# A change to a kernel

A Trainium2 kernel in raw Bass. Each change is traced through the code before it is run; then its result is given, and at the end why.

## The inputs

The reference program's inputs, by name, type and shape:

~~~text
L0_attn_x: float32 [2, 2048, 256]
L0_attn_ln1_g: float32 [256]
L0_attn_ln1_b: float32 [256]
L0_attn_in_proj_w: float32 [256, 1024]
L0_attn_conv_w: float32 [512, 1, 4]
L0_attn_conv_b: float32 [512]
L0_attn_x_proj_w: float32 [512, 48]
L0_attn_dt_proj_w: float32 [16, 512]
L0_attn_dt_proj_b: float32 [512]
L0_attn_A_log: float32 [512, 16]
L0_attn_D: float32 [512]
L0_attn_out_proj_w: float32 [512, 256]
L0_attn_ln2_g: float32 [256]
L0_attn_ln2_b: float32 [256]
L0_attn_ffn_w1: float32 [256, 1024]
L0_attn_ffn_b1: float32 [1024]
L0_attn_ffn_w2: float32 [1024, 256]
L0_attn_ffn_b2: float32 [256]
L0_ffn_w_gate: float32 [704, 256]
L0_ffn_w_up: float32 [704, 256]
L0_ffn_w_down: float32 [256, 704]
L1_attn_in_proj_weight: float32 [768, 256]
L1_attn_in_proj_bias: float32 [768]
L1_attn_out_proj_weight: float32 [256, 256]
L1_attn_out_proj_bias: float32 [256]
L1_ffn_qweights: int32 [6, 256, 256]
L1_ffn_scales: float32 [6, 256, 16]
L1_ffn_biases: float32 [6, 256]
L1_ffn_lora_a: float32 [6, 32, 256]
L1_ffn_lora_b: float32 [6, 256, 32]
L1_ffn_ln_gamma: float32 [3, 256]
L1_ffn_ln_beta: float32 [3, 256]
~~~

## The kernel

This version passes the check below. Parts that the changes do not touch are left out, as marked.

~~~python
from contextlib import ExitStack
import numpy as np
import concourse.bass as bass
from concourse import mybir
from concourse.alu_op_type import AluOpType as ALU
F32 = mybir.dt.float32
F32R = mybir.dt.float32r
I32 = mybir.dt.int32
ACT = mybir.ActivationFunctionType
AX = mybir.AxisListType
P = 128
B, L, D = 2, 2048, 256
TC = 128
NC = L // TC
TOK = B * TC
DI, NS, RK, NTAP = 512, 16, 16, 4
DG = DI // P
KD = D // P
FF = 1024
FG = FF // P
IQ = 704
IH = IQ // 2
# ... lines 23 to 25 left out
GR = 88
NGP = IQ // GR
# ... lines 28 to 46 stand in the diff
         + [(f"hqT{_k}", "act") for _k in range(3)] + [("dn", "act")],
}
OWN = {"A": -1, "B": -1, "C": -2, "M": 0, "F": 1}
# ... lines 50 to 62 stand in the diff
         ("M", "hqT0"), ("M", "hqT1"), ("M", "hqT2")],
    11: [("M", "dn"), ("F", "dt0"), ("F", "dt1")],
# ... lines 65 to 70 left out
def there(chunk):
    return 0 <= chunk < NC
def place_of(group, name):
    names = [n for n, _ in USES[group]]
    at = names.index(name)
    who = USES[group][at][1]
    return at + 1, who, sum(w == who for _, w in USES[group][:at + 1])
def count(group, who=None):
    return sum(who is None or w == who for _, w in USES[group])
ORDER = [(_c + OWN[_g], _g, _n) for _c in PERIODS for _s in range(NS) for _g, _n in PE_SLOT.get(_s, [])
         if there(_c + OWN[_g])]
BANK = {_key: _k % NBANK for _k, _key in enumerate(ORDER)}
# ... lines 83 to 89 stand in the diff
    op_stats=5, x1_stats=5, b0_stats=5, b1_stats=5, b2_stats=5,
    op_rstd=1, x1_rstd=1, b0_rstd=1, b1_rstd=1, b2_rstd=1, xht_ready=1, h_ready=1,
# ... lines 92 to 94 left out
for _g in USES:
# ... lines 96 to 98 left out
def value(chunk, name, k):
    return (chunk + 1) * PER[name] + k
def program(nc, x, ln1_g, ln1_b, in_proj_w, conv_w, conv_b, x_proj_w, dt_proj_w, dt_proj_b, A_log, Dskip,
            out_proj_w, ln2_g, ln2_b, ffn_w1, ffn_b1, ffn_w2, ffn_b2, w_gate, w_up, w_down,
            qkv_w, qkv_b, ao_w, ao_b, qweights, scales, biases, lora_a, lora_b, ln_gamma, ln_beta, out):
    ctx = ExitStack()
    with ctx:
        def sb(name, shape, dt=F32, stack=ctx):
# ... lines 107 to 114 stand in the diff
        w_out = sb("w_out", [P, DG, D])
        w_f1 = sb("w_f1", [P, KD, FF])
        w_f2 = sb("w_f2", [P, FG, D])
        w_g = sb("w_g", [P, KD, IQ])
        w_u = sb("w_u", [P, KD, IQ])
        w_d = sb("w_d", [P, IK, D])
        w_qkv = sb("w_qkv", [P, KD, QKV])
# ... lines 122 to 128 stand in the diff
        bf1 = sb("bf1", [P, FG])
        g1c, b1c = sb("g1c", [P, KD]), sb("b1c", [P, KD])
        g2c, b2c = sb("g2c", [P, KD]), sb("b2c", [P, KD])
        lgc, lbc = sb("lgc", [P, 3, KD]), sb("lbc", [P, 3, KD])
        aneg = sb("aneg", [P, DG, NS])
        ident = sb("ident", [P, P])
# ... lines 135 to 141 stand in the diff
        c_load, c_done, c_prep, c_pe, c_ev, c_pool = (
            sem(n) for n in ("const_loaded", "const_ready", "prep_dve", "prep_pe", "prep_evac", "prep_pool"))
        p_act = sem("prep_act")
        def fp4_dve_scale(v, src, rows, nb, amax, scl, rcp, done, wait):
            v.tensor_reduce(out=amax, in_=src, op=ALU.max, axis=AX.X, apply_absolute_value=True).then_inc(*done)
            wait()
            v.tensor_scalar(scl, amax, 1.0 / 6.0, 1e-12, ALU.mult, ALU.max).then_inc(*done)
# ... lines 149 to 152 left out
        with ExitStack() as pre:
# ... lines 154 to 159 left out
            sc_raw = sb("sc_raw", [P, NLIN * KD, D // QB], F32, pre)
            la_raw = sb("la_raw", [LR, NLIN, D], F32, pre)
# ... lines 162 to 175 stand in the diff
                (w_dt[64:80, :], dt_proj_w),
# ... lines 177 to 186 stand in the diff
                (bf1[:, :], ffn_b1.rearrange("(k p) -> p k", p=P)),
# ... lines 188 to 229 left out
            with nc.Block() as block:
# ... lines 231 to 256 left out
                def _(dve):
# ... lines 258 to 283 left out
                    v.tensor_tensor(lv, lv, sc_raw[:, :, :].rearrange("p i s -> p (i s)")[:, :, None]
                                    .to_broadcast([P, NLIN * KD * D // QB, QB]), ALU.mult).then_inc(c_prep, 1)
                    wait_prep()
                    dve.wait_ge(p_act, 1)
                    v.tensor_scalar(aneg[:, :, :], aneg[:, :, :], -1.0, None, ALU.mult).then_inc(c_prep, 1)
# ... lines 289 to 297 stand in the diff
                @block.scalar
# ... lines 299 to 310 left out
                def _(pe):
# ... lines 312 to 314 left out
                    for n, (dst, parts) in enumerate(turns):
                        if n >= NBANK:
                            pe.wait_ge(c_ev, n - NBANK + 1)
                        for src, rows, cols, at in parts:
                            last = nc.tensor.transpose(bank[n % NBANK][0:cols, at:at + rows], src,
# ... lines 320 to 323 left out
                    for n, (i, k) in enumerate(folds):
# ... lines 325 to 331 left out
                        nc.tensor.matmul(dst[:, 0:D], la_raw[:, i, k * P:(k + 1) * P], lb_t[:, i, :],
                                         start=False, stop=True, skip_group_check=True).then_inc(c_pe, 1)
        x_t = sb("x_t", [P, B, D])
        xn = [sb(f"xn{p}", [P, B, D]) for p in range(2)]
        xhf = sb("xhf", [P, B, D])
# ... lines 337 to 343 stand in the diff
        bc = [sb(f"bc{p}", [64, TOK], F32R) for p in range(2)]
        dtl = sb("dtl", [80, TOK])
        decay = [sb(f"decay{k}", [P, DG * B, SEG]) for k in range(4)]
        drive = [sb(f"drive{k}", [P, DG * B, SEG]) for k in range(2)]
        bc_sb = [sb(f"bc_sb{k}", [P, TOK]) for k in range(2)]
# ... lines 349 to 356 stand in the diff
        lin = sb("lin", [P, B, QKV])
        flat = lin[:, :, :].rearrange("p j n -> p (j n)")
# ... lines 359 to 362 left out
        s1 = sb("s1", [P, B, D])
# ... lines 364 to 370 left out
        prod = hq_t[:, 0:2, :]
# ... lines 372 to 374 left out
        def filled(group, chunk, name):
            return S["pe_" + group], value(chunk, "pe_" + group, place_of(group, name)[0])
        def emptied(group, chunk, name):
            _, who, k = place_of(group, name)
            return S[f"{who}_{group}"], value(chunk, f"{who}_{group}", k)
        def dense(group, chunk, name):
            return bank[BANK[chunk, group, name]]
        def spread(chunk, n):
            return bc_ps[(chunk * NS + n) % NSPREAD]
        def fl(buf):
            return buf[:, :, :].rearrange("p j d -> p (j d)")
        def pe_body(pe, c):
# ... lines 387 to 392 left out
            def turn(dst, pieces, group):
                for n, src in enumerate(pieces):
                    rows = src.shape[1]
                    last = t.transpose(dst[0:rows, n * P:(n + 1) * P], src, ident[:, :])
                last.then_inc(S["pe_" + group], 1)
            def token_blocks(buf):
                return [buf[:, j, k * P:(k + 1) * P] for k in range(KD) for j in range(B)]
            def tokens(dst, lhs, rhs, kp, group, row=None):
                for j in range(B):
                    for k in range(kp):
                        last = t.matmul(dst[:, j * D:(j + 1) * D], lhs(k, j), rhs(k),
                                        start=(k == 0 and j == 0), stop=(row is None and k == kp - 1),
                                        skip_group_check=True)
                if row is not None:
                    last = t.matmul(dst[:, 0:B * D], ident[0:NROW, row:row + 1].to_broadcast([NROW, P]),
                                    b_rows[:, None, :].to_broadcast([NROW, B, D]), start=False, stop=True,
                                    skip_group_check=True)
                last.then_inc(S["pe_" + group], 1)
# ... lines 411 to 419 stand in the diff
                elif name[:2] == "f1":
                    m = int(name[2])
                    dst = dense("A", tc, name)
                    pe.wait_ge(*emptied("A", tc, "u2T"))
                    for a in range(2):
                        for k in range(KD):
                            last = t.matmul(dst[:, a * TOK:(a + 1) * TOK],
                                            w_f1[:, k, (2 * m + a) * P:(2 * m + a + 1) * P], op_a[:, k, :],
                                            start=(k == 0 and a == 0), stop=(k == KD - 1), skip_group_check=True)
# ... lines 429 to 435 stand in the diff
                    pe.wait_ge(S["h_ready"], value(tc, "h_ready", 1))
                    turn(dst, token_blocks(h[q]), "B")
                elif name == "b0a":
                    pe.wait_ge(*emptied("B", tc, "xn1T"))
                    tokens(dst, tile_of(op_b), lambda k: w_l[:, 0, k, :], KD, "B", 0)
                elif name[:3] == "qkv":
# ... lines 442 to 457 stand in the diff
                elif name == "h1T":
                    pe.wait_ge(*emptied("B", tc, "b0b"))
# ... lines 460 to 469 stand in the diff
                    pe.wait_ge(*emptied("B", uc, "b1a"))
# ... lines 471 to 517 stand in the diff
                else:
                    m = int(name[2])
                    pe.wait_ge(S["xp_split"], value(fc, "xp_split", 1))
                    for a in range(2):
                        last = t.matmul(dst[:, a * TOK:(a + 1) * TOK],
# ... lines 523 to 525 left out
            def mid_use(name):
# ... lines 527 to 530 left out
                elif name[:3] == "hqT":
                    m = int(name[3])
                    pe.wait_ge(S["quant_pool"], value(c, "quant_pool", 6))
                    for a in range(2):
                        k = 2 * m + a
                        rows = P if k < IK - 1 else IL
                        for j in range(B):
                            last = t.transpose(dst[0:rows, (2 * a + j) * P:(2 * a + j + 1) * P],
# ... lines 539 to 544 left out
                else:
                    j, half = int(name[1]), int(name[2])
                    pe.wait_ge(*emptied("M", c, "xqT"))
                    wt = w_g if name[0] == "g" else w_u
                    for k in range(KD):
                        last = t.matmul(dst[:, 0:IH], xq_t[:, k, j, :],
# ... lines 551 to 564 stand in the diff
                if at >= 0:
                    pe.wait_ge(S["hc_done"], value(at // NS, "hc_done", at % NS + 1))
                dst = spread(chunk, n)
                for k, r in enumerate((n, NS + n)):
                    last = t.matmul(dst[:, k, :], pick[:, r:r + 1].to_broadcast([64, P]), bc[chunk % 2][:, :],
                                    start=(k == 0), stop=True, skip_group_check=True)
                last.then_inc(S["bc_spread"], 1)
            for s in range(NS):
                if tail and s == 0:
# ... lines 574 to 580 stand in the diff
                    pe.wait_ge(S["hc_done"], value(c, "hc_done", s))
# ... lines 582 to 584 left out
                if front and s >= NS - 2:
                    if s == NS - 2:
                        pe.wait_ge(*emptied("F", fc, "xp"))
# ... lines 588 to 603 left out
        def act_body(act, c):
# ... lines 605 to 607 left out
            def two(dst, src, func, scale, bias, group):
                for k in range(2):
                    last = a_.activation(dst(k), src[:, k * TOK:(k + 1) * TOK], func, scale=scale(k), bias=bias(k))
                last.then_inc(S["act_" + group], 1)
# ... lines 612 to 637 left out
            for s in range(NS):
# ... lines 639 to 657 left out
                if scan:
                    if s == 2:
                        act.wait_ge(*filled("M", c, "xqT"))
                        a_.activation(xq_t[:, :, :, :].rearrange("p k b t -> p (k b t)"), dense("M", c, "xqT")[:, :],
                                      ACT.Copy).then_inc(S["act_M"], 1)
                    if s in (3, 4):
                        j = s - 3
                        for half in range(2):
                            act.wait_ge(*filled("M", c, f"g{j}{half}"))
# ... lines 667 to 673 stand in the diff
                    if s in (4, 5):
                        for m in (0, 1) if s == 4 else (2, 3):
                            act.wait_ge(*filled("A", tc, f"f1{m}"))
                            two(lambda k: wide[:, 2 * m + k, :], dense("A", tc, f"f1{m}"), ACT.Gelu_apprx_tanh,
                                lambda k: 1.0, lambda k: bf1[:, 2 * m + k:2 * m + k + 1], "A")
# ... lines 679 to 691 stand in the diff
                        for k, (row, sign) in enumerate(((2, 1.0), (3, -1.0))):
                            a_.activation(sd[:, 4 + k, :], sd[:, row, :], ACT.Exp, scale=sign * HD ** -0.5)\
                                .then_inc(S["attn_exp"], 1)
                    if s == 14:
                        act.wait_ge(*filled("B", tc, "ctxT"))
# ... lines 697 to 702 left out
                if front:
# ... lines 704 to 711 left out
                    if s == 5:
                        act.wait_ge(*filled("F", fc, "uT"))
                        act.wait_ge(S["u_saved"], value(fc - 1, "u_saved", 1))
                        for k in range(KD):
                            last = a_.activation(u_now[:, k, :, :],
                                                 dense("F", fc, "uT")[:, k * TOK:(k + 1) * TOK]
# ... lines 718 to 733 stand in the diff
                            .then_inc(S["u_saved"], 1)
                    if s == 9:
                        act.wait_ge(*filled("F", fc, "xp"))
# ... lines 737 to 777 left out
        def pool_body(pool, c):
            g_ = nc.gpsimd
            tc, uc, fc, p, q = c - 1, c - 2, c + 1, c % 2, (c + 1) % 2
            scan, tail, front = there(c), there(tc), there(fc)
            def drive_state(chunk, n):
# ... lines 783 to 787 left out
                g_.tensor_tensor(d[:, :, 1:SEG].rearrange("p (g b) t -> p g b t", b=B),
                                 wx[chunk % 2][:, :, :].rearrange("p g (b t) -> p g b t", b=B),
                                 bc_sb[n % 2][:, :].rearrange("p (b t) -> p b t", b=B)[:, None, :, :]
                                 .to_broadcast([P, DG, B, TC]), ALU.mult).then_inc(S["drive_ready"], 1)
            def blocks(buf, n):
                return buf[:, 0:n, None].to_broadcast([P, n, QB])
            def scale_in(chunk, src, dst, nb, dve_at):
                pool.wait_ge(S["quant_dve"], value(chunk, "quant_dve", dve_at))
                g_.tensor_tensor(dst, src, blocks(rcp, nb), ALU.mult).then_inc(S["quant_pool"], 1)
# ... lines 797 to 802 stand in the diff
            for s in range(NS):
                if scan and s + 1 < NS:
                    drive_state(c, s + 1)
                if front and s == NS - 1:
                    pool.wait_ge(S["dtw_ready"], value(fc, "dtw_ready", 3))
                    drive_state(fc, 0)
                if scan:
# ... lines 810 to 812 left out
                    if s in (5, 7):
                        j = (s - 5) // 2
                        if j == 0:
                            pool.wait_ge(*filled("M", c, "xqT"))
                        scale_in(c, hq[:, j, :].rearrange("p (s b) -> p s b", b=QB),
                                 q1.rearrange("p (s b) -> p s b", b=QB), IQ // QB, 12 + 8 * j)
                    if s in (6, 9):
                        j = (s - 6) // 3
# ... lines 821 to 827 stand in the diff
                    for part, dst in ((1, kd_), (2, vd_)):
                        pv = [lin[:, j, :].rearrange("p (h c d) -> p h c d", c=3, d=HD)[:, :, part, :] for j in range(B)]
                        g_.tensor_tensor(dst.rearrange("p (h d) -> p h d", d=HD), pv[0], pv[1],
                                         ALU.subtract).then_inc(S["kv_diff"], 1)
                if front:
# ... lines 833 to 853 left out
                    if s == 12:
                        pool.wait_ge(S["sp_act"], value(fc, "sp_act", 1))
                        g_.tensor_scalar(tmp_u, wx[q][:, :, :], 1.0, -1.0, ALU.add, ALU.add).then_inc(S["sp_pool"], 1)
                        pool.wait_ge(S["sp_pool"], value(fc, "sp_pool", 1))
                        g_.tensor_tensor(tmp_u, wx[q][:, :, :], tmp_u, ALU.subtract).then_inc(S["sp_pool"], 1)
                    if s == 15:
                        if tail:
                            pool.wait_ge(S["attn_dve"], value(tc, "attn_dve", 12))
# ... lines 862 to 869 stand in the diff
                        root("b0_rstd", "b0_stats", tc)
                    if s == 15:
# ... lines 872 to 877 stand in the diff
            scan, tail, last_tail, front = there(c), there(tc), there(uc), there(fc)
# ... lines 879 to 907 left out
            def halves(b_):
                return b_[:, :].rearrange("p (j d) -> p j d", j=B)
# ... lines 910 to 928 left out
            def up_times_gate(j):
                for half in range(2):
                    dve.wait_ge(*filled("M", c, f"u{j}{half}"))
# ... lines 932 to 959 stand in the diff
                    dve.wait_ge(S["s0_ready"], value(tc, "s0_ready", 1))
                    dve.wait_ge(S["x_again"], value(tc, "x_again", 16))
                    v.tensor_tensor(x1[q][:, :, :], x1[q][:, :, :], s0[:, :, :], ALU.add).then_inc(S["x1_ready"], 1)
# ... lines 963 to 966 left out
                if s == 10:
                    dve.wait_ge(*filled("B", tc, "b0a"))
# ... lines 969 to 980 stand in the diff
                        dve.wait_ge(*filled("M", c, "dn"))
# ... lines 982 to 992 left out
                if s == 13:
# ... lines 994 to 1004 left out
                            .then_inc(S["attn_dve"], 1)
# ... lines 1006 to 1037 stand in the diff
                if s == 10:
                    dve.wait_ge(*filled("F", fc, "xp"))
                    dve.wait_ge(S["xp_split"], value(fc, "xp_split", 1))
                    v.tensor_tensor(bc[q][32:64, :], dense("F", fc, "xp")[32:64, 0:TOK], bc[q][32:64, :].bitcast(F32),
                                    ALU.subtract).then_inc(S["dve_F"], 1)
                if s == 13:
                    dve.wait_ge(S["sp_act"], value(fc, "sp_act", 2))
                    v.tensor_tensor(dt[q][:, :, :], dt[q][:, :, :], tmp_l, ALU.add).then_inc(S["dtw_ready"], 1)
                    dve.wait_ge(S["sp_pool"], value(fc, "sp_pool", 2))
                    dve.wait_ge(S["dtw_ready"], value(fc, "dtw_ready", 1))
                    v.tensor_tensor(dt[q][:, :, :], dt[q][:, :, :], tmp_u, ALU.add).then_inc(S["dtw_ready"], 1)
                    dve.wait_ge(S["dtw_ready"], value(fc, "dtw_ready", 2))
                    v.tensor_tensor(wx[q][:, :, :], dt[q][:, :, :], xc[:, :, :], ALU.mult).then_inc(S["dtw_ready"], 1)
# ... lines 1051 to 1095 left out
        with nc.Block() as block:
# ... lines 1097 to 1115 left out
                    pe_body(pe, c)
            @block.vector
# ... lines 1118 to 1124 stand in the diff
        'L0_attn_x_proj_w', 'L0_attn_dt_proj_w', 'L0_attn_dt_proj_b', 'L0_attn_A_log', 'L0_attn_D',
        'L0_attn_out_proj_w', 'L0_attn_ln2_g', 'L0_attn_ln2_b', 'L0_attn_ffn_w1', 'L0_attn_ffn_b1',
# ... lines 1127 to 1143 left out
~~~

## The check

Each version is built for the chip and then run in the instruction-level simulator with its race detector on. The run must end, and the outputs must be finite and agree with the reference within bounds. A version can fail by a data race, a semaphore race, a deadlock, NaN or inf, wrong values, a read of memory that it has not written, or a refusal by the build. The simulator fills memory that was never written with NaN and refuses most reads of bytes that still belong to an earlier tile.

## Change 1, to the kernel above

~~~diff
--- before.py
+++ after.py
@@ -28,19 +28,18 @@
 NH, HD = 16, 16
 QKV = 3 * D
 NLIN, LR = 6, 32
-NROW = NLIN + 2
-ROW_AO, ROW_F2 = NLIN, NLIN + 1
+NROW = NLIN // 2
 EPS = 1e-5
 SEG = TC + 1
 XW = NTAP - 1 + TC
 MAGIC = 1.5 * 2 ** 22
 NUDGE = float(1 - 2.0 ** -24)
 USES = {
-    "A": [("op", "dve"), ("u2T", "act")] + [(f"f1{_m}", "act") for _m in range(4)] + [("f2", "dve")],
-    "B": [("xn1T", "act"), ("b0a", "dve"), ("qkv0", "dve"), ("qkv1", "dve"), ("qkv2", "act"), ("qkv3", "act"),
+    "A": [("ygT0", "act"), ("ygT1", "act"), ("op", "dve"), ("u2T", "act")] + [(f"f1{_m}", "act") for _m in range(4)] + [("f2", "dve")],
+    "B": [("xn1T", "act"), ("b0a", "dve"), ("qkv0", "dve"), ("qkv1", "dve"), ("qkv2", "dve"), ("qkv3", "dve"),
           ("b0T", "act"), ("b0b", "dve"), ("ctxT", "act"), ("h1T", "act"), ("ao", "dve"), ("b1a", "dve")],
     "C": [("b1T", "act"), ("b1b", "dve"), ("h2T", "act"), ("b2a", "dve"), ("b2T", "act"), ("b2b", "dve")],
-    "F": [("uT", "act"), ("xi0", "act"), ("xi1", "act"), ("z0", "act"), ("z1", "act"), ("xp", "dve"),
+    "F": [("uT", "act")] + [(f"xi{_g}", "dve") for _g in range(DG)] + [("z0", "act"), ("z1", "act"), ("xp", "dve"),
           ("dt0", "act"), ("dt1", "act")],
     "M": [("xqT", "act")] + [(f"{_n}{_j}{_h}", "act" if _n == "g" else "dve")
                              for _j in range(2) for _n in "gu" for _h in range(2)]
@@ -50,13 +49,13 @@
 NBANK = 3
 NSPREAD = 3
 PE_SLOT = {
-    1: [("C", "b1T"), ("A", "op")],
-    2: [("M", "xqT"), ("C", "b1b")],
-    3: [("M", "g00"), ("M", "g01"), ("M", "u00"), ("M", "u01"), ("A", "u2T"), ("C", "h2T")],
-    4: [("M", "g10"), ("M", "g11"), ("M", "u10"), ("M", "u11"), ("A", "f10"), ("A", "f11"), ("C", "b2a")],
+    1: [("C", "b1T"), ("A", "ygT0"), ("A", "ygT1")],
+    2: [("A", "op"), ("M", "xqT"), ("C", "b1b")],
+    3: [("M", "g00"), ("M", "g01"), ("M", "u00"), ("M", "u01"), ("C", "h2T")],
+    4: [("M", "g10"), ("M", "g11"), ("M", "u10"), ("M", "u11"), ("A", "u2T"), ("A", "f10"), ("A", "f11"), ("C", "b2a")],
     5: [("A", "f12"), ("A", "f13"), ("F", "uT")],
-    6: [("A", "f2"), ("C", "b2T"), ("F", "xi0")],
-    7: [("C", "b2b"), ("F", "xi1")],
+    6: [("C", "b2T"), ("F", "xi0"), ("F", "xi1"), ("A", "f2")],
+    7: [("C", "b2b"), ("F", "xi2"), ("F", "xi3")],
     8: [("F", "z0"), ("F", "z1")],
     9: [("B", "xn1T"), ("F", "xp")],
     10: [("B", "b0a"), ("B", "qkv0"), ("B", "qkv1"), ("B", "qkv2"), ("B", "qkv3"),
@@ -83,7 +82,8 @@
 EARLIER = {_key: ORDER[_k - NBANK] for _k, _key in enumerate(ORDER) if _k >= NBANK}
 PER = dict(
     f_stats=4, f_small=10, f_norm=4, u_saved=1, xp_split=1,
-    sp_act=2, sp_pool=2, dtw_ready=3,
+    sp_act=2, sp_pool=2, dtw_ready=3, conv_done=3 * DG, xc_ready=2,
+    s_bias=1, h_bias=3,
     bc_spread=NS, bc_sbuf=NS, decay_ready=NS, drive_ready=2 * NS, scan_done=NS, hc_done=NS,
     carry_saved=NS, y_summed=NS + 1,
     yg_ready=2, quant_dve=24, quant_pool=6, s0_ready=1, x1_ready=1,
@@ -107,8 +107,7 @@
             return stack.enter_context(nc.sbuf_tensor(name, shape, dt))
         def sem(name):
             return ctx.enter_context(nc.semaphore(name))
-        w_tap = sb("w_tap", [P, NTAP, KD, DI])
-        w_z = sb("w_z", [P, KD, DI])
+        w_in = sb("w_in", [P, KD, 2 * DI])
         d_diag = sb("d_diag", [P, DG, P])
         w_x = sb("w_x", [P, DG, 80])
         w_dt = sb("w_dt", [80, DI])
@@ -122,7 +121,11 @@
         w_ao = sb("w_ao", [P, KD, D])
         w_l = sb("w_l", [P, NLIN, KD, D])
         b_rows = sb("b_rows", [NROW, D])
-        b_qkv = sb("b_qkv", [2, QKV // 2])
+        b_f2 = sb("b_f2", [P, D])
+        b_qkv = sb("b_qkv", [P, QKV])
+        b_ao = sb("b_ao", [P, D])
+        b_l = sb("b_l", [P, 3, D])
+        cw = sb("cw", [P, DG, NTAP])
         cb = sb("cb", [P, DG])
         dtb = sb("dtb", [P, DG])
         dsk = sb("dsk", [P, DG])
@@ -135,7 +138,7 @@
         pick = sb("pick", [64, 2 * NS], F32R)
         mhalf, epsc, mone = (sb(n, [P, 2]) for n in ("mhalf", "epsc", "mone"))
         zero8 = sb("zero8", [P, DG * B])
-        y_ps = [ctx.enter_context(nc.psum_tensor(f"y_ps{j}", [P, 2 * TOK], F32)) for j in range(2)]
+        y_ps = [ctx.enter_context(nc.psum_tensor(f"y_ps{j}", [P, DI], F32)) for j in range(2)]
         bc_ps = [ctx.enter_context(nc.psum_tensor(f"bc_ps{k}", [P, 2, TOK], F32)) for k in range(NSPREAD)]
         bank = [ctx.enter_context(nc.psum_tensor(f"bank{k}", [P, 512], F32)) for k in range(NBANK)]
         S = {name: sem(name) for name in PER}
@@ -162,14 +165,10 @@
             lb_raw = sb("lb_raw", [P, NLIN, KD, LR], F32, pre)
             lb_t = sb("lb_t", [LR, NLIN, D], F32, pre)
             al_raw = sb("al_raw", [P, DG, NS], F32, pre)
-            xi_raw = sb("xi_raw", [P, KD, DI], F32, pre)
-            cw_raw = sb("cw_raw", [P, DI, NTAP], F32, pre)
             qt = sb("qt", [P, 2, 2 * NGP * P], F32, pre)
             q_amax, q_scl, q_rcp = (sb(n, [P, 128], F32, pre) for n in ("q_amax", "q_scl", "q_rcp"))
             loads = [
-                (xi_raw[:, :, :], in_proj_w[:, 0:DI].rearrange("(k p) n -> p k n", p=P)),
-                (w_z[:, :, :], in_proj_w[:, DI:2 * DI].rearrange("(k p) n -> p k n", p=P)),
-                (cw_raw[:, :, :], conv_w.rearrange("d o t -> o d t").to_broadcast([P, DI, NTAP])),
+                (w_in[:, :, :], in_proj_w.rearrange("(k p) n -> p k n", p=P)),
                 (w_x[:, :, 0:32], x_proj_w[:, RK:RK + 2 * NS].rearrange("(k p) n -> p k n", p=P)),
                 (w_x[:, :, 32:64], x_proj_w[:, RK:RK + 2 * NS].rearrange("(k p) n -> p k n", p=P)),
                 (w_x[:, :, 64:80], x_proj_w[:, 0:RK].rearrange("(k p) n -> p k n", p=P)),
@@ -177,10 +176,12 @@
                 (w_out[:, :, :], out_proj_w.rearrange("(k p) n -> p k n", p=P)),
                 (w_f1[:, :, :], ffn_w1.rearrange("(k p) n -> p k n", p=P)),
                 (w_f2[:, :, :], ffn_w2.rearrange("(k p) n -> p k n", p=P)),
-                (b_rows[0:NLIN, :], biases),
-                (b_rows[ROW_AO:ROW_AO + 1, :], ao_b[None, :]),
-                (b_rows[ROW_F2:ROW_F2 + 1, :], ffn_b2[None, :]),
-                (b_qkv[:, :], qkv_b.rearrange("(h n) -> h n", h=2)),
+                (b_rows[:, :], biases.rearrange("(i k) d -> i k d", k=2)[:, 0, :]),
+                (b_l[:, :, :], biases.rearrange("(i k) d -> i k d", k=2)[None, :, 1, :].to_broadcast([P, 3, D])),
+                (b_f2[:, :], ffn_b2[None, :].to_broadcast([P, D])),
+                (b_qkv[:, :], qkv_b[None, :].to_broadcast([P, QKV])),
+                (b_ao[:, :], ao_b[None, :].to_broadcast([P, D])),
+                (cw[:, :, :], conv_w.rearrange("(k p) o t -> p k (o t)", p=P)),
                 (cb[:, :], conv_b.rearrange("(k p) -> p k", p=P)),
                 (dtb[:, :], dt_proj_b.rearrange("(k p) -> p k", p=P)),
                 (dsk[:, :], Dskip.rearrange("(k p) -> p k", p=P)),
@@ -289,9 +290,6 @@
                     dve.wait_ge(c_done, 6)
                     v.tensor_copy(pick[0:32, :], ident[0:32, 0:32]).then_inc(c_prep, 1)
                     v.tensor_copy(pick[32:64, :], ident[32:64, 32:64]).then_inc(c_prep, 1)
-                    for tap in range(NTAP):
-                        v.tensor_tensor(w_tap[:, tap, :, :], xi_raw[:, :, :],
-                                        cw_raw[:, None, :, tap].to_broadcast([P, KD, DI]), ALU.mult).then_inc(c_prep, 1)
                     for g in range(DG):
                         v.tensor_scalar(d_diag[:, g, :], ident[:, :], dsk[:, g:g + 1], None, ALU.mult)\
                             .then_inc(c_prep, 1)
@@ -337,7 +335,7 @@
         u_t = sb("u_t", [P, KD, B, XW])
         u_now = u_t[:, :, :, NTAP - 1:XW]
         xq_t = sb("xq_t", [P, KD, B, TC])
-        sz = [sb(f"sz{p}", [P, DG, TOK]) for p in range(2)]
+        sz = [sb(f"sz{p}", [P, B, DI]) for p in range(2)]
         xc = sb("xc", [P, DG, TOK])
         dt = [sb(f"dt{p}", [P, DG, TOK]) for p in range(2)]
         wx = [sb(f"wx{p}", [P, DG, TOK]) for p in range(2)]
@@ -349,8 +347,11 @@
         carry = sb("carry", [P, NS, DG * B])
         wide = sb("wide", [P, FG, TOK])
         tmp_l, tmp_u = wide[:, 0:4, :], wide[:, 4:8, :]
+        yg_t = wide[:, 0:4, :]
         xht = sb("xht", [P, B, D])
         s0 = sb("s0", [P, B, D])
+        s0b = sb("s0b", [P, B, D])
+        hb = sb("hb", [P, B, D])
         op_a = sb("op_a", [P, KD, TOK])
         op_b = sb("op_b", [P, KD, TOK])
         hq = sb("hq", [P, B, IQ])
@@ -411,9 +412,14 @@
             def tile_of(buf):
                 return lambda k, j: buf[:, k, j * P:(j + 1) * P]
             def tail_a(name):
-                if name == "op":
+                if name[:3] == "ygT":
+                    m = int(name[3])
                     pe.wait_ge(S["yg_ready"], value(tc, "yg_ready", 2))
-                    tokens(dense("A", tc, name), tile_of(sz[q]), lambda k: w_out[:, k, :], DG, "A")
+                    turn(dense("A", tc, name), [sz[q][:, j, k * P:(k + 1) * P] for k in (2 * m, 2 * m + 1) for j in range(B)],
+                         "A")
+                elif name == "op":
+                    pe.wait_ge(*emptied("A", tc, "ygT1"))
+                    tokens(dense("A", tc, name), tile_of(yg_t), lambda k: w_out[:, k, :], DG, "A")
                 elif name == "u2T":
                     pe.wait_ge(S["xht_ready"], value(tc, "xht_ready", 1))
                     turn(dense("A", tc, name), token_blocks(xht), "A")
@@ -429,7 +435,7 @@
                     last.then_inc(S["pe_A"], 1)
                 else:
                     pe.wait_ge(*emptied("A", tc, "f13"))
-                    tokens(dense("A", tc, name), tile_of(wide), lambda k: w_f2[:, k, :], FG, "A", ROW_F2)
+                    tokens(dense("A", tc, name), tile_of(wide), lambda k: w_f2[:, k, :], FG, "A")
             def tail_b(name):
                 dst = dense("B", tc, name)
                 if name == "xn1T":
@@ -442,16 +448,15 @@
                     j, half = int(name[3]) // 2, int(name[3]) % 2
                     pe.wait_ge(*emptied("B", tc, "xn1T"))
                     for k in range(KD):
-                        t.matmul(dst[:, 0:384], op_b[:, k, j * P:(j + 1) * P],
-                                 w_qkv[:, k, half * 384:(half + 1) * 384], start=(k == 0), stop=False)
-                    t.matmul(dst[:, 0:384], ident[0:2, half:half + 1].to_broadcast([2, P]), b_qkv[:, :],
-                             start=False, stop=True).then_inc(S["pe_B"], 1)
+                        last = t.matmul(dst[:, 0:384], op_b[:, k, j * P:(j + 1) * P],
+                                        w_qkv[:, k, half * 384:(half + 1) * 384], start=(k == 0), stop=(k == KD - 1))
+                    last.then_inc(S["pe_B"], 1)
                 elif name == "b0T":
                     pe.wait_ge(*emptied("B", tc, "b0a"))
                     turn(dst, token_blocks(xht), "B")
                 elif name == "b0b":
                     pe.wait_ge(*emptied("B", tc, "b0T"))
-                    tokens(dst, tile_of(op_a), lambda k: w_l[:, 1, k, :], KD, "B", 1)
+                    tokens(dst, tile_of(op_a), lambda k: w_l[:, 1, k, :], KD, "B")
                 elif name == "ctxT":
                     pe.wait_ge(S["attn_dve"], value(tc, "attn_dve", 12))
                     turn(dst, token_blocks(ctx_), "B")
@@ -460,10 +465,10 @@
                     turn(dst, token_blocks(h[q]), "B")
                 elif name == "b1a":
                     pe.wait_ge(*emptied("B", tc, "h1T"))
-                    tokens(dst, tile_of(op_b), lambda k: w_l[:, 2, k, :], KD, "B", 2)
+                    tokens(dst, tile_of(op_b), lambda k: w_l[:, 2, k, :], KD, "B", 1)
                 else:
                     pe.wait_ge(*emptied("B", tc, "ctxT"))
-                    tokens(dst, tile_of(prod), lambda k: w_ao[:, k, :], KD, "B", ROW_AO)
+                    tokens(dst, tile_of(prod), lambda k: w_ao[:, k, :], KD, "B")
             def tail_c(name):
                 dst = dense("C", uc, name)
                 if name == "b1T":
@@ -471,47 +476,40 @@
                     turn(dst, token_blocks(xht), "C")
                 elif name == "b1b":
                     pe.wait_ge(*emptied("C", uc, "b1T"))
-                    tokens(dst, tile_of(op_a), lambda k: w_l[:, 3, k, :], KD, "C", 3)
+                    tokens(dst, tile_of(op_a), lambda k: w_l[:, 3, k, :], KD, "C")
                 elif name == "h2T":
                     pe.wait_ge(*emptied("C", uc, "b1b"))
                     turn(dst, token_blocks(h[p]), "C")
                 elif name == "b2a":
                     pe.wait_ge(*emptied("C", uc, "h2T"))
-                    tokens(dst, tile_of(op_b), lambda k: w_l[:, 4, k, :], KD, "C", 4)
+                    tokens(dst, tile_of(op_b), lambda k: w_l[:, 4, k, :], KD, "C", 2)
                 elif name == "b2T":
                     pe.wait_ge(*emptied("C", uc, "b2a"))
                     turn(dst, token_blocks(xht), "C")
                 else:
                     pe.wait_ge(*emptied("C", uc, "b2T"))
-                    tokens(dst, tile_of(op_a), lambda k: w_l[:, 5, k, :], KD, "C", 5)
+                    tokens(dst, tile_of(op_a), lambda k: w_l[:, 5, k, :], KD, "C")
             def front_use(name):
                 dst = dense("F", fc, name)
                 if name == "uT":
                     pe.wait_ge(S["f_norm"], value(fc, "f_norm", 2))
                     turn(dst, token_blocks(xhf), "F")
                 elif name[:2] == "xi":
-                    m = int(name[2])
+                    g = int(name[2])
                     pe.wait_ge(*emptied("F", fc, "uT"))
-                    for a in range(2):
-                        for tap in range(NTAP):
-                            for k in range(KD):
-                                last = t.matmul(dst[:, a * TOK:(a + 1) * TOK],
-                                                w_tap[:, tap, k, (2 * m + a) * P:(2 * m + a + 1) * P],
-                                                u_t[:, k, :, tap:tap + TC],
-                                                start=(k == 0 and tap == 0 and a == 0),
-                                                stop=(k == KD - 1 and tap == NTAP - 1), skip_group_check=True)
+                    for k in range(KD):
+                        last = t.matmul(dst[:, 0:B * XW], w_in[:, k, g * P:(g + 1) * P], u_t[:, k, :, :],
+                                        start=(k == 0), stop=(k == KD - 1))
                     last.then_inc(S["pe_F"], 1)
                 elif name[0] == "z":
-                    m = int(name[1])
+                    j = int(name[1])
                     pe.wait_ge(*emptied("F", fc, "uT"))
-                    for a in range(2):
-                        for k in range(KD):
-                            last = t.matmul(dst[:, a * TOK:(a + 1) * TOK],
-                                            w_z[:, k, (2 * m + a) * P:(2 * m + a + 1) * P], u_now[:, k, :, :],
-                                            start=(k == 0 and a == 0), stop=(k == KD - 1), skip_group_check=True)
+                    for k in range(KD):
+                        last = t.matmul(dst[:, :], u_now[:, k, j, :], w_in[:, k, DI:2 * DI],
+                                        start=(k == 0), stop=(k == KD - 1))
                     last.then_inc(S["pe_F"], 1)
                 elif name == "xp":
-                    pe.wait_ge(*emptied("F", fc, "xi1"))
+                    pe.wait_ge(S["xc_ready"], value(fc, "xc_ready", 2))
                     for k in range(DG):
                         last = t.matmul(dst[0:80, 0:TOK], w_x[:, k, :], xc[:, k, :], start=(k == 0), stop=(k == DG - 1))
                     last.then_inc(S["pe_F"], 1)
@@ -551,14 +549,16 @@
                                         wt[:, k, half * IH:(half + 1) * IH], start=(k == 0), stop=(k == KD - 1))
                     last.then_inc(S["pe_M"], 1)
             def sum_y(hc, stop):
-                for m in range(2):
-                    last = t.matmul(y_ps[m][:, :], ident[:, :], hc[:, 4 * m:4 * m + 4, 1:SEG],
-                                    start=False, stop=stop, skip_group_check=True)
+                for j in range(B):
+                    for g in range(DG):
+                        last = t.matmul(y_ps[j][:, g * P:(g + 1) * P], hc[:, g * B + j, 1:SEG], ident[:, :],
+                                        start=False, stop=stop, is_transpose=True, skip_group_check=True)
                 last.then_inc(S["y_summed"], 1)
             def skip_y():
-                for g in range(DG):
-                    last = t.matmul(y_ps[g // 2][:, (g % 2) * TOK:(g % 2 + 1) * TOK], d_diag[:, g, :], xc[:, g, :],
-                                    start=(g % 2 == 0), stop=False, skip_group_check=True)
+                for j in range(B):
+                    for g in range(DG):
+                        last = t.matmul(y_ps[j][:, g * P:(g + 1) * P], xc[:, g, j * P:(j + 1) * P], d_diag[:, g, :],
+                                        start=(g == 0), stop=False, skip_group_check=True)
                 last.then_inc(S["y_summed"], 1)
             def broadcast(chunk, n):
                 at = chunk * NS + n - NSPREAD
@@ -574,7 +574,7 @@
                     pe.wait_ge(S["hc_done"], value(tc, "hc_done", NS))
                     sum_y(decay[(NS - 1) % 4], True)
                 if scan and s == 1:
-                    pe.wait_ge(S["act_F"], value(c, "act_F", place_of("F", "xi1")[2]))
+                    pe.wait_ge(S["xc_ready"], value(c, "xc_ready", 2))
                     pe.wait_ge(S["yg_ready"], value(c - 1, "yg_ready", 2))
                     skip_y()
                 if scan and s:
@@ -667,7 +667,12 @@
                             a_.activation(hq[:, j, half * IH:(half + 1) * IH], dense("M", c, f"g{j}{half}")[:, 0:IH],
                                           ACT.Silu).then_inc(S["act_M"], 1)
                 if tail:
-                    if s == 3:
+                    if s == 1:
+                        for m in range(2):
+                            act.wait_ge(*filled("A", tc, f"ygT{m}"))
+                            a_.activation(yg_t[:, 2 * m:2 * m + 2, :].rearrange("p a n -> p (a n)"),
+                                          dense("A", tc, f"ygT{m}")[:, :], ACT.Copy).then_inc(S["act_A"], 1)
+                    if s == 4:
                         act.wait_ge(*filled("A", tc, "u2T"))
                         two(lambda k: op_a[:, k, :], dense("A", tc, "u2T"), ACT.Identity, lambda k: g2c[:, k:k + 1],
                             lambda k: b2c[:, k:k + 1], "A")
@@ -679,13 +684,6 @@
                     if s == 9:
                         act.wait_ge(*filled("B", tc, "xn1T"))
                         copy(op_b, dense("B", tc, "xn1T"), "B")
-                    if s == 10:
-                        for k in (2, 3):
-                            act.wait_ge(*filled("B", tc, f"qkv{k}"))
-                            if k == 2 and scan:
-                                act.wait_ge(S["quant_pool"], value(c, "quant_pool", 6))
-                            a_.activation(lin[:, 1, (k - 2) * 384:(k - 1) * 384], dense("B", tc, f"qkv{k}")[:, 0:384],
-                                          ACT.Copy).then_inc(S["act_B"], 1)
                     if s == 12:
                         gelu_block("B", tc, 0)
                         act.wait_ge(S["attn_dve"], value(tc, "attn_dve", 5))
@@ -718,16 +716,15 @@
                                                  .rearrange("p (b t) -> p b t", b=B),
                                                  ACT.Identity, scale=g1c[:, k:k + 1], bias=b1c[:, k:k + 1])
                         last.then_inc(S["act_F"], 1)
-                    if s in (6, 7):
-                        m = s - 6
-                        act.wait_ge(*filled("F", fc, f"xi{m}"))
-                        two(lambda k: xc[:, 2 * m + k, :], dense("F", fc, f"xi{m}"), ACT.Silu, lambda k: 1.0,
-                            lambda k: cb[:, 2 * m + k:2 * m + k + 1], "F")
                     if s == 8:
                         for m in range(2):
-                            act.wait_ge(*filled("F", fc, f"z{m}"))
-                            a_.activation(sz[q][:, 2 * m:2 * m + 2, :].rearrange("p a n -> p (a n)"),
-                                          dense("F", fc, f"z{m}")[:, :], ACT.Silu).then_inc(S["act_F"], 1)
+                            act.wait_ge(*emptied("F", fc, f"xi{2 * m + 1}"))
+                            xm = xc[:, 2 * m:2 * m + 2, :].rearrange("p a n -> p (a n)")
+                            a_.activation(xm, xm, ACT.Silu).then_inc(S["xc_ready"], 1)
+                        for j in range(B):
+                            act.wait_ge(*filled("F", fc, f"z{j}"))
+                            a_.activation(sz[q][:, j, :], dense("F", fc, f"z{j}")[:, :], ACT.Silu)\
+                                .then_inc(S["act_F"], 1)
                         act.wait_ge(*emptied("F", fc, "uT"))
                         a_.activation(u_t[:, :, :, 0:NTAP - 1].rearrange("p k b t -> p (k b) t"),
                                       u_t[:, :, :, TC:XW].rearrange("p k b t -> p (k b) t"), ACT.Copy)\
@@ -797,6 +794,9 @@
             def scale_out(chunk, src, dst, nb, dve_at):
                 pool.wait_ge(S["quant_dve"], value(chunk, "quant_dve", dve_at))
                 g_.tensor_tensor(dst, src, blocks(scl, nb), ALU.mult).then_inc(S["quant_pool"], 1)
+            def bias_h(chunk, blk):
+                g_.tensor_tensor(hb[:, :, :], h[chunk % 2][:, :, :], b_l[:, blk, None, :].to_broadcast([P, B, D]),
+                                 ALU.add).then_inc(S["h_bias"], 1)
             def root(name, of, chunk):
                 pool.wait_ge(S[of], value(chunk, of, 5))
                 g_.tensor_tensor(rstd[:, :], veps[:, :], mhalf[:, :], ALU.pow).then_inc(S[name], 1)
@@ -821,7 +821,6 @@
                         scale_out(c, q1.rearrange("p (s b) -> p s b", b=QB),
                                   hq[:, j, :].rearrange("p (s b) -> p s b", b=QB), IQ // QB, 16 + 8 * j)
                 if tail and s == 11:
-                    pool.wait_ge(*emptied("B", tc, "qkv1"))
                     pool.wait_ge(*emptied("B", tc, "qkv3"))
                     if scan:
                         pool.wait_ge(*filled("M", c, "hqT2"))
@@ -862,8 +861,18 @@
                         scale_in(fc, xn[q][:, :, :].rearrange("p j (s b) -> p (j s) b", b=QB),
                                  q1[:, 0:B * D].rearrange("p (s b) -> p s b", b=QB), B * D // QB, 4)
                 if tail:
-                    if s == 1:
+                    if s == 2:
                         root("op_rstd", "op_stats", tc)
+                        g_.tensor_tensor(s0b[:, :, :], s0[:, :, :], b_f2[:, None, :].to_broadcast([P, B, D]),
+                                         ALU.add).then_inc(S["s_bias"], 1)
+                    if s == 9:
+                        pool.wait_ge(S["h_ready"], value(tc, "h_ready", 1))
+                        if there(uc):
+                            pool.wait_ge(*emptied("C", uc, "b2b"))
+                        bias_h(tc, 0)
+                    if s == 14:
+                        pool.wait_ge(*emptied("B", tc, "b0b"))
+                        bias_h(tc, 1)
                     if s == 7:
                         root("x1_rstd", "x1_stats", tc)
                     if s == 10:
@@ -872,6 +881,8 @@
                         root("b1_rstd", "b1_stats", tc)
                 if there(uc) and s == 4:
                     root("b2_rstd", "b2_stats", uc)
+                    pool.wait_ge(*emptied("C", uc, "b1b"))
+                    bias_h(uc, 2)
         def dve_body(dve, c):
             v = nc.vector
             tc, uc, fc, p, q = c - 1, c - 2, c + 1, c % 2, (c + 1) % 2
@@ -932,28 +943,30 @@
                     dve.wait_ge(*emptied("M", c, f"g{j}{half}"))
                     hs = hq[:, j, half * IH:(half + 1) * IH]
                     v.tensor_tensor(hs, hs, dense("M", c, f"u{j}{half}")[:, 0:IH], ALU.mult).then_inc(S["dve_M"], 1)
-            def add_block(group, chunk, name):
+            def add_block(group, chunk, blk):
+                name = f"b{blk}b"
                 dve.wait_ge(*filled(group, chunk, name))
-                v.tensor_tensor(fl(h[chunk % 2]), dense(group, chunk, name)[:, :], fl(h[chunk % 2]), ALU.add)\
+                dve.wait_ge(S["h_bias"], value(chunk, "h_bias", blk + 1))
+                v.tensor_tensor(fl(h[chunk % 2]), dense(group, chunk, name)[:, :], fl(hb), ALU.add)\
                     .then_inc(S["dve_" + group], 1)
             def tail_slot(s):
                 if s == 0:
                     dve.wait_ge(S["y_summed"], value(tc, "y_summed", NS + 1))
                     dve.wait_ge(S["act_F"], value(tc, "act_F", place_of("F", "z1")[2]))
-                    for m in range(2):
-                        gz = sz[q][:, 2 * m:2 * m + 2, :].rearrange("p a n -> p (a n)")
-                        v.tensor_tensor(gz, y_ps[m][:, :], gz, ALU.mult).then_inc(S["yg_ready"], 1)
-                if s == 1:
+                    for j in range(B):
+                        v.tensor_tensor(sz[q][:, j, :], y_ps[j][:, :], sz[q][:, j, :], ALU.mult).then_inc(S["yg_ready"], 1)
+                if s == 2:
                     dve.wait_ge(*filled("A", tc, "op"))
                     dve.wait_ge(S["f_norm"], value(tc, "f_norm", 4))
                     v.tensor_tensor(fl(s0), dense("A", tc, "op")[:, :], fl(xn[q]), ALU.add).then_inc(S["dve_A"], 1)
                     dve.wait_ge(*emptied("A", tc, "op"))
                     norm_stats(s0, "op_stats", tc)
-                if s == 2:
+                if s == 3:
                     norm_apply(xht, s0, "op_rstd", tc, "xht_ready")
                 if s == 7:
                     dve.wait_ge(*filled("A", tc, "f2"))
-                    v.tensor_tensor(fl(s0), dense("A", tc, "f2")[:, :], fl(s0), ALU.add).then_inc(S["dve_A"], 1)
+                    dve.wait_ge(S["s_bias"], value(tc, "s_bias", 1))
+                    v.tensor_tensor(fl(s0), dense("A", tc, "f2")[:, :], fl(s0b), ALU.add).then_inc(S["dve_A"], 1)
                     dve.wait_ge(*emptied("A", tc, "f2"))
                     dve.wait_ge(*emptied("M", tc, "dn"))
                     v.tensor_tensor(s0[:, :, :], s0[:, :, :], gate[:, :, :], ALU.mult).then_inc(S["s0_ready"], 1)
@@ -969,12 +982,13 @@
                     norm_stats(halves(dense("B", tc, "b0a")), "b0_stats", tc)
                 if s == 11:
                     norm_apply(xht, halves(dense("B", tc, "b0a")), "b0_rstd", tc, "dve_B")
-                    for k in range(2):
+                    for k in range(4):
+                        j, half = k // 2, k % 2
                         dve.wait_ge(*filled("B", tc, f"qkv{k}"))
                         if k == 0 and scan:
                             dve.wait_ge(S["quant_pool"], value(c, "quant_pool", 6))
-                        v.tensor_copy(lin[:, 0, k * 384:(k + 1) * 384], dense("B", tc, f"qkv{k}")[:, 0:384])\
-                            .then_inc(S["dve_B"], 1)
+                        v.tensor_tensor(lin[:, j, half * 384:(half + 1) * 384], dense("B", tc, f"qkv{k}")[:, 0:384],
+                                        b_qkv[:, half * 384:(half + 1) * 384], ALU.add).then_inc(S["dve_B"], 1)
                 if s == 12:
                     dve.wait_ge(S["kv_diff"], value(tc, "kv_diff", 2))
                     if scan:
@@ -1006,32 +1020,55 @@
                     dve.wait_ge(S["attn_dve"], value(tc, "attn_dve", 10))
                     for j in range(B):
                         v.tensor_tensor(cx[j], cx[j], head(lin, 1, 2), ALU.add).then_inc(S["attn_dve"], 1)
-                    add_block("B", tc, "b0b")
+                    add_block("B", tc, 0)
                 if s == 15:
                     dve.wait_ge(*filled("B", tc, "b1a"))
                     norm_stats(halves(dense("B", tc, "b1a")), "b1_stats", tc)
                     dve.wait_ge(*filled("B", tc, "ao"))
                     if there(tc - 1):
                         dve.wait_ge(S["stored"], value(tc - 1, "stored", 16))
-                    v.tensor_copy(fl(s1), dense("B", tc, "ao")[:, :]).then_inc(S["dve_B"], 1)
+                    v.tensor_tensor(s1[:, :, :], halves(dense("B", tc, "ao")), b_ao[:, None, :].to_broadcast([P, B, D]),
+                                    ALU.add).then_inc(S["dve_B"], 1)
             def last_slot(s):
                 if s == 0:
                     norm_apply(xht, halves(dense("B", uc, "b1a")), "b1_rstd", uc, "dve_B")
                 if s == 2:
-                    add_block("C", uc, "b1b")
+                    add_block("C", uc, 1)
                 if s == 4:
                     dve.wait_ge(*filled("C", uc, "b2a"))
                     norm_stats(halves(dense("C", uc, "b2a")), "b2_stats", uc)
                 if s == 5:
                     norm_apply(xht, halves(dense("C", uc, "b2a")), "b2_rstd", uc, "dve_C")
                 if s == 8:
-                    add_block("C", uc, "b2b")
+                    add_block("C", uc, 2)
                 if s == 10:
                     dve.wait_ge(S["gate_ready"], value(uc, "gate_ready", 1))
                     v.tensor_tensor(s1[:, :, :], s1[:, :, :], gate[:, :, :], ALU.mult).then_inc(S["final_ready"], 1)
                     dve.wait_ge(S["final_ready"], value(uc, "final_ready", 1))
                     v.tensor_tensor(s1[:, :, :], s1[:, :, :], x1[p][:, :, :], ALU.add).then_inc(S["final_ready"], 1)
+            def conv(m):
+                for tap in range(NTAP):
+                    for g in (2 * m, 2 * m + 1):
+                        if tap == 0:
+                            dve.wait_ge(*filled("F", fc, f"xi{g}"))
+                            if g == 0 and scan:
+                                dve.wait_ge(S["y_summed"], value(c, "y_summed", 1))
+                        else:
+                            dve.wait_ge(S["conv_done"], value(fc, "conv_done", 6 * m + 2 * tap - 1 + g % 2))
+                        xt = dense("F", fc, f"xi{g}")[:, 0:B * XW].rearrange("p (b t) -> p b t", b=B)[:, :, tap:tap + TC]
+                        xo = xc[:, g, :].rearrange("p (b t) -> p b t", b=B)
+                        if tap == 0:
+                            v.tensor_scalar(xo, xt, cw[:, g, 0:1], cb[:, g:g + 1], ALU.mult, ALU.add)\
+                                .then_inc(S["conv_done"], 1)
+                        elif tap < NTAP - 1:
+                            v.scalar_tensor_tensor(xo, xt, cw[:, g, tap:tap + 1], xo, ALU.mult, ALU.add)\
+                                .then_inc(S["conv_done"], 1)
+                        else:
+                            v.scalar_tensor_tensor(xo, xt, cw[:, g, tap:tap + 1], xo, ALU.mult, ALU.add)\
+                                .then_inc(S["dve_F"], 1)
             def front_slot(s):
+                if s in (6, 7):
+                    conv(s - 6)
                 if s == 2:
                     dve.wait_ge(S["x_loaded"], value(fc, "x_loaded", 16))
                     stats(x_t, f_st, f_mv, "f_stats", fc)
@@ -1118,7 +1155,7 @@
             def _(dve):
                 for k in range(4):
                     nc.vector.memset(decay[k][:, :, 0], 0.0).then_inc(c_prep, 1)
-                dve.wait_ge(c_prep, 6 * 3 + 5 + NTAP + DG + 4)
+                dve.wait_ge(c_prep, 6 * 3 + 5 + DG + 4)
                 for c in PERIODS:
                     dve_body(dve, c)
 _INS = ['L0_attn_x', 'L0_attn_ln1_g', 'L0_attn_ln1_b', 'L0_attn_in_proj_w', 'L0_attn_conv_w', 'L0_attn_conv_b',
~~~

### Trace

1. The diff, hunk by hunk.
- Constants: `NROW` 8 to 3. `USES`: A gains `ygT0/1` (act); B's `qkv2/3` move to dve; F has four `xi` uses on dve.
- `PE_SLOT`: ygT in slot 1, `op` in 2, `u2T` in 4, `f2` last in 6, `xi` in pairs in 6 and 7.
- `PER`: `conv_done`=12, `xc_ready`=2, `s_bias`=1, `h_bias`=3.
- Tensors: `w_in` replaces `w_tap`, `w_z`; broadcast bias tensors and `cw` added; `y_ps` [P, 512]; `sz` becomes token-major; `s0b`, `hb`, `yg_t` added.
- Preparation: loads changed, four `w_tap` products dropped, final `c_prep` wait lowered.
- PE: ygT turns, `op` from `yg_t`, biases off the PE, `xi`, `z`, `xp`, `sum_y`, `skip_y`.
- ACT: ygT copies, u2T at s=4, in-place Silu of `xc`, `z` per j; qkv copies removed.
- Pool: `bias_h`, `s0b`, moved root, one qkv wait removed.
- DVE: `conv`, four qkv adds, `add_block`, op/norm moved one slot later.

2. Space. Removed: `w_tap` 16384 B and `w_z` 4096 B per partition. Added: `w_in` 8192, `b_f2` 1024, `b_qkv` +1536, `b_ao` 1024, `b_l` 3072, `cw` 64, `s0b` and `hb` 4096. The net is -1472 B, and the preparation scratch shrinks too. PSUM is 2 + 3 + 3 = 8 banks of 2 KiB. Both fit.

3. Preparation. Exactly `NTAP` increments of `c_prep` vanish, and the wait becomes `6 * 3 + 5 + DG + 4`. The load list feeds left-out code, so its count cannot be followed there. `cw` is [128, 4, 4] on both sides; `b_l` is [128, 3, 256]. `b_rows` holds biases 0, 2, 4, addressed as rows 0, 1, 2 by b0a, b1a, b2a; `b_l` holds 1, 3, 5 for b0b, b1b, b2b. The values agree.

4. Does `conv` count correctly? For m=0: tap 0 increments `conv_done` to 1 (g0) and 2 (g1). Tap 1 waits `6*0+2-1+g%2` = 1, 2 and raises it to 3, 4. Tap 2 waits 3, 4 and gives 5, 6. Tap 3 waits 5, 6 and increments `dve_F` instead. For m=1 the base is 6, the last wait is 12 for g3, and PER is 12. Each chained read of `xc` therefore has its wait. One PSUM input, `xt`, and fp32 [P, 1] scalars are legal on VectorE. The slice `tap:tap + TC` ends at 131 = XW, inside the 262 written columns.

5. Who still reads `xc` when tap 0 overwrites it? `skip_y` of chunk c does; `dve.wait_ge(S["y_summed"], value(c, "y_summed", 1))` covers it before g0, and the other g follow on the same queue. The earlier xp read ended before DVE's `filled("F", fc, "xp")` wait of the preceding period, and the wx product, DVE's own, comes before the `hc_done` increments that the PE waits for ahead of the xi0 that DVE waits for. ACT's Silu waits `emptied` xi1 = `dve_F` 2 and xi3 = 4. xp and `skip_y` wait `xc_ready` 2. Closed.

6. The history columns of `u_t`: xi now reads columns 0 to 130, including the three that ACT rewrites at s=8. That rewrite follows the waits for xi1 and xi3 emptied, so all four xi matmuls have finished. On the fill side, ACT waited for the preceding `u_saved` before the uT copy whose `act_F` increment the PE waits for. A zero history gives a zero product because the projection has no bias. Closed.

7. Layout of y. `skip_y` gives out[t, d] = xc[d, t] * D[d]; its g=0 matmul clears bank y_ps[j], and g=1..3 overwrite clear bits. `sum_y` passes `hc[:, g * B + j, 1:SEG]` as lhsT and ident as rhs with `is_transpose=True`, `start=False`. Does a transpose accumulate? The Trainium skill's PSUM page says that a transpose of 1- or 2-byte elements never does; these are fp32, for which it says that the bit is set, but it does not state the addition. The operand order matches `in.T @ identity`, and fp32 goes to fp32. This remains the one numerical uncertainty.

8. ygT: pieces are ordered (k, j), four of 128 columns; `yg_t[:, 2m:2m+2, :]` flattens to the same order, and `tile_of(yg_t)` picks it back. `yg_t` aliases `tmp_l`. The last `tmp_l` reader is DVE at s=13; ACT's copy waits for ygT, which waits for `yg_ready` from a later DVE instruction. The gelu writes to `wide` wait for f1, issued after `op` on the PE, whose matmuls complete in order. `sz[q]` is rewritten only after a z fill, also later on the PE. Closed.

9. Bank order with NBANK=3, a wait on the third use before. u2T needs g11 emptied; b2a needs u2T (ACT s=4); uT needs b2a (DVE s=5); b2T needs f12; xi0 needs f13; xi1 needs uT; f2 needs b2T; b2b needs xi0 (DVE s=6); xi2 needs xi1; xi3 needs f2, emptied in `tail_slot(7)`. Could DVE reach `conv(1)` first and block on xi3? Only if `front_slot(7)` is called ahead of `tail_slot(7)`; the calls are left out. The printed definitions run tail, last, front, but that does not settle the call order. z0 then needs b2b (DVE s=8), z1 xi2, xn1T xi3, xp z0. In slot 10, qkv2 needs b0a, qkv3 needs qkv0, both consumed by DVE in s=11 in order. No cycle appears in the printed lines.

10. `xht` and `op_a`: DVE's op normalisation at s=3 follows `filled` op, after b1T on the PE. The b2 normalisation at s=5 follows `filled` b2a, which stands after u2T in slot 4. u2T's copy to `op_a` follows b1b, and b2T follows f13 on the PE. Closed.

11. `hb`: bias 0 at s=9 waits `h_ready` and the preceding chunk's b2b; bias 1 at s=14 waits b0b; bias 2 at s=4 waits b1b. b2b, b0b and b1b are the DVE instructions that last read `hb`; `h_ready`, b0b and b1b stand for those that last wrote `h`. The increments run 1, 2, 3 per chunk, with chunk tc starting at s=9 after uc's third at s=4. `add_block` waits `blk + 1`. At s=9 Pool has already issued drive 10, so waiting for that DVE slot closes no printed loop. Pool operands are all SBUF.

12. `s0b`: Pool's root waits `op_stats` 5, after `s0` was written; DVE waits `s_bias` before overwriting `s0`. The preceding read of `s0b` precedes these stats on DVE, with an `emptied` f2 wait between. Closed.

13. qkv: DVE increments `dve_B` for b0a, then qkv0 to qkv3, b0b, ao, b1a, the order of `USES`. `lin` is guarded by `quant_pool` 6 before k=0, and one Pool wait on qkv3 (value 5) now covers all four. The add has one PSUM input and one SBUF input. The removed ACT copies take with them only waits that these replace.

14. Weighing. No certain fault was found. The riskiest new access is the fp32 transpose accumulation in `sum_y`, resting on bits that `skip_y` sets with `start=(g == 0)` and on the fp32 exception; next is the hidden slot call order of step 9. For the in-place `xc` rewrite, the `y_summed` wait closes the hazard. The forecast is that the version passes, with wrong values or a deadlock as the residual risks.

Verdict before the run: it passes the check (chance of passing: 71 in 100).

### Result

The version passed the check. It also gave the right result on a Trainium2 chip.

## Why change 1 passed

A near version failed with a data race:

~~~text
RaceCondition: Single-core race (core 0)
WRITE(hb) without proper synchronization with prior op READ(hb) which is DVE instruction #2344, but this WRITE is only synchronized with DVE instructions through #2343.
Prior Instruction I-20034 : DVE TensorTensor wait:S[h_bias]>=48 out=[dt.float32@h0_set:[[512, 128], [1, 512]]] in=[dt.float32@bank1_set:[[512, 128], [1, 512]], dt.float32@hb_set:[[512, 128], [1, 512]]] op=AluOpType.add  update:S[dve_C]++1
Current Instruction I-2833 :  PL TensorTensor wait:S[h_ready]>=17 out=[dt.float32@hb_set:[[512, 128], [1, 512]]] in=[dt.float32@h1_set:[[512, 128], [1, 512]], dt.float32@b_l_set:[[768, 128], [0, 2], [1, 256]]] op=AluOpType.add  update:S[h_bias]++1
~~~

From that version to this one:

~~~diff
--- before.py
+++ after.py
@@ -868,4 +868,6 @@
                     if s == 9:
                         pool.wait_ge(S["h_ready"], value(tc, "h_ready", 1))
+                        if there(uc):
+                            pool.wait_ge(*emptied("C", uc, "b2b"))
                         bias_h(tc, 0)
                     if s == 14:
~~~

`hb` is one buffer that serves three biases of each chunk, so every Pool write must follow the DVE read of the previous contents. The weakest point is `bias_h(tc, 0)` at s=9: in the same period DVE runs `add_block("C", uc, 2)` at s=8, which reads `hb` for the older chunk. Being a slot earlier in the loop orders nothing across engines.

The line that keeps it right is `pool.wait_ge(*emptied("C", uc, "b2b"))`, because b2b's `dve_C` increment sits on that very `add_block`. The later writes have their own: `emptied("B", tc, "b0b")` and `emptied("C", uc, "b1b")`.

The near version lacks only this wait and its guard. Its message names the pair. DVE I-20034 waits `h_bias>=48`, which is (14+1)*3+3, block 2 of chunk 14, and reads `hb`. Pool I-2833 waits `h_ready>=17`, which is 15+1+1, chunk 15, and writes `hb`. The `h_ready` wait orders Pool only through DVE #2343; the read is #2344.

The deciding rule, that a cross-engine reuse needs a wait that covers the last reader, comes from the message and the code. The Trainium skill's overview also says that engines synchronise only through semaphores. The near version on a chip: not run.

The trace in hindsight. The forecast was right. Step 11 decided it: it matched each `hb` write with the `add_block` that last read the buffer, including b2b of the preceding chunk, although step 14 ranked `sum_y` and the hidden slot call order of step 9 as riskiest.

Step 1 is false in "biases off the PE": b0a, b1a and b2a still pass rows 0, 1 and 2 to `tokens`; only b0b, b1b, b2b, qkv, ao and f2 moved. Step 3 had this right.

Step 7 left open whether an fp32 transpose adds with `start=False`; the correct chip result settles that for this use. Step 9 left the slot call order, which is not printed, unresolved; the completed run settles that no deadlock follows. Step 3's load count rested on left-out lines.

To carry over. When a change stages several uses through one buffer filled on one engine and read on another, match every refill with a wait that covers the last read of the previous use, also where that use belongs to an older chunk in the same period.
